# A change to a kernel

A Trainium2 kernel in Tile for eight cores. Each change is traced through the code before it is run; then its result is given, and at the end why.

## The inputs

From the reference program:

~~~python
kernel_name = 'mk_prb_d2_jaxref_r4_662963'
~~~

The reference program's inputs, by name, type and shape, before any split over the cores:

~~~text
L0_attn_x: bfloat16 [8, 512, 256]
L0_attn_w_down_q: bfloat16 [128, 256]
L0_attn_w_down_kv: bfloat16 [128, 256]
L0_attn_w_up_q: bfloat16 [1024, 128]
L0_attn_w_up_k: bfloat16 [1024, 128]
L0_attn_w_up_v: bfloat16 [1024, 128]
L0_attn_w_out: bfloat16 [256, 1024]
L0_attn_ln_scale: bfloat16 [256]
L0_attn_ln_bias: bfloat16 [256]
L0_ffn_w1: bfloat16 [1024, 256]
L0_ffn_b1: bfloat16 [1024]
L0_ffn_w2: bfloat16 [256, 1024]
L0_ffn_b2: bfloat16 [256]
L1_attn_Wq: bfloat16 [256, 256]
L1_attn_Wk: bfloat16 [256, 256]
L1_attn_Wv: bfloat16 [256, 256]
L1_attn_Wo: bfloat16 [256, 256]
L1_ffn_Wg: bfloat16 [256, 8]
L1_ffn_bg: bfloat16 [8]
L1_ffn_W1: bfloat16 [8, 256, 1024]
L1_ffn_b1: bfloat16 [8, 1024]
L1_ffn_W2: bfloat16 [8, 1024, 256]
L1_ffn_b2: bfloat16 [8, 256]
~~~

## The kernel

This version passes the check below.

~~~python
import numpy as np
import concourse.bass as bass
from concourse import mybir
F32 = mybir.dt.float32
F32R = mybir.dt.float32r
BF = mybir.dt.bfloat16
FH = mybir.dt.float16
A = mybir.AluOpType
AF = mybir.ActivationFunctionType
AX = mybir.AxisListType.X
S, D, H, DH, NP = 512, 256, 16, 64, 8
EPS = 1e-5
def input_shard_spec():
    return {"L0_attn_x": (("core_a", "core_b", "hbm"), None, None)}
def _rope_tables():
    inv = 1.0 / 10000.0 ** (np.arange(0, 64, 2, dtype=np.float32) / 64)
    fr = np.outer(np.arange(S, dtype=np.float32), inv)
    cos = np.concatenate([np.cos(fr), np.cos(fr)], -1)[:, ::2].T
    sin = np.concatenate([np.sin(fr), np.sin(fr)], -1)[:, ::2].T
    ct = np.concatenate([cos] * 4, 0)
    st = np.concatenate([-sin, sin, -sin, sin], 0)
    return ct.astype(np.float32), st.astype(np.float32)
def kernel(tc, ins, outs):
    nc = tc.nc
    ACT, DVE, POOL, PE = nc.scalar, nc.vector, nc.gpsimd, nc.tensor
    ct_np, st_np = _rope_tables()
    rope_d = nc.inline_tensor(np.stack([ct_np, st_np], 1))
    ident_d = nc.inline_tensor(np.eye(128, dtype=np.float32))
    bdm = np.zeros((128, 4, 17), np.float32)
    for h in range(4):
        bdm[32 * h : 32 * h + 32, h] = 1
    tri = (np.arange(128)[:, None] <= np.arange(128)[None, :]).astype(np.float32)
    mask_d = nc.inline_tensor(np.concatenate([bdm.reshape(128, 68), tri], 1))
    pi = np.arange(128)
    ohm = np.zeros((128, 512), np.float32)
    ohm[:, 0:128] = pi[:, None] % 16 == pi[None, :] % 16
    ohm[:, 128:256] = pi[:, None] < pi[None, :]
    ohm[:, 256:320] = (pi[:, None] // 16 == (np.arange(64) % 8)[None, :])
    ohm[:, 320:352] = 512 * (np.arange(32) % 8)[None, :] + 1
    route_d = nc.inline_tensor(ohm)
    iota_d = nc.inline_tensor(np.broadcast_to(np.arange(512, dtype=np.float16), (128, 512)).copy())
    from contextlib import ExitStack
    with ExitStack() as es:
        cp = es.enter_context(tc.sbuf_pool(name="const", bufs=1))
        l0_es = es.enter_context(ExitStack())
        lp = l0_es.enter_context(tc.sbuf_pool(name="l0", bufs=1))
        early_es = l0_es.enter_context(ExitStack())
        ep = early_es.enter_context(tc.sbuf_pool(name="early", bufs=1))
        ps2 = es.enter_context(tc.psum_pool(name="ps2", bufs=2))
        ps1 = es.enter_context(tc.psum_pool(name="ps1", bufs=2))
        psS = es.enter_context(tc.psum_pool(name="psS", bufs=2))
        def P2(name="p2"):
            return ps2.tile([128, 2, 512], F32, name="p2")
        def P1(shape=None, dt=F32):
            return ps1.tile(shape or [128, 512], dt, name="p1")
        alt = [0]
        def PA(shape=None, dt=F32):
            alt[0] ^= 1
            return P1(shape, dt) if alt[0] else PS(shape, dt)
        def PS(shape=None, dt=F32):
            return psS.tile(shape or [128, 512], dt, name="s")
        def sb(shape, dt, name):
            return cp.tile(shape, dt, name=name)
        def l0(shape, dt, name, **kw):
            return lp.tile(shape, dt, name=name, **kw)
        def el(shape, dt, name):
            return ep.tile(shape, dt, name=name)
        flip = [0]
        def evac(out, in_, eng=None):
            if eng is None:
                flip[0] ^= 1
                eng = "v" if flip[0] else "s"
            if eng == "v":
                DVE.tensor_copy(out, in_)
            else:
                ACT.copy(out, in_)
        xb = el([128, 4, D], BF, "xb")
        nc.sync.dma_start(out=xb[:], in_=ins["L0_attn_x"][0].rearrange("(t p) d -> p t d", p=128))
        identf = sb([128, 128], F32, "identf")
        nc.scalar.dma_start(out=identf[:], in_=ident_d[:, :])
        wdn = el([128, 2, D], BF, "wdn")
        nc.scalar.dma_start(out=wdn[:, 0, :], in_=ins["L0_attn_w_down_q"][:, :])
        nc.scalar.dma_start(out=wdn[:, 1, :], in_=ins["L0_attn_w_down_kv"][:, :])
        vec = el([128, 128], BF, "vec")
        nc.scalar.dma_start(out=vec[0:64, :], in_=ins["L1_ffn_b1"][:, :].rearrange("e (f p) -> (e f) p", p=128))
        nc.scalar.dma_start(out=vec[64:72, :], in_=ins["L0_ffn_b1"][:].rearrange("(f p) -> f p", p=128))
        nc.scalar.dma_start(out=vec[72:74, :], in_=ins["L0_attn_ln_scale"][:].rearrange("(f p) -> f p", p=128))
        nc.scalar.dma_start(out=vec[74:76, :], in_=ins["L0_attn_ln_bias"][:].rearrange("(f p) -> f p", p=128))
        wup = []
        for nm in ("q", "k", "v"):
            t = el([128, 8, 128], BF, "wup" + nm)
            nc.sync.dma_start(out=t[:], in_=ins["L0_attn_w_up_" + nm][:, :].rearrange("(a p) c -> p a c", p=128))
            wup.append(t)
        rope = l0([128, 2, S], F32, "rope")
        nc.sync.dma_start(out=rope[:], in_=rope_d[:, :, :])
        w1 = el([128, 8, D], BF, "w1")
        nc.sync.dma_start(out=w1[:], in_=ins["L0_ffn_w1"][:, :].rearrange("(a p) d -> p a d", p=128))
        w2 = el([128, 2, 1024], BF, "w2")
        nc.sync.dma_start(out=w2[:], in_=ins["L0_ffn_w2"][:, :].rearrange("(a p) d -> p a d", p=128))
        wout = el([128, 2, 1024], BF, "wout")
        nc.sync.dma_start(out=wout[:], in_=ins["L0_attn_w_out"][:, :].rearrange("(a p) d -> p a d", p=128))
        b2row = sb([1, D], BF, "b2row")
        nc.sync.dma_start(out=b2row[:], in_=ins["L0_ffn_b2"][:].rearrange("(o d) -> o d", o=1))
        wl1 = sb([128, 4, 2, D], BF, "wl1")
        for i, nm in enumerate(("Wq", "Wk", "Wv", "Wo")):
            nc.sync.dma_start(out=wl1[:, i], in_=ins["L1_attn_" + nm][:, :].rearrange("(a p) d -> p a d", p=128))
        wg = sb([128, 2, 8], BF, "wg")
        nc.sync.dma_start(out=wg[:], in_=ins["L1_ffn_Wg"][:, :].rearrange("(a p) e -> p a e", p=128))
        bgr = sb([1, 8], BF, "bgr")
        nc.sync.dma_start(out=bgr[:], in_=ins["L1_ffn_bg"][:].rearrange("(o d) -> o d", o=1))
        b2e = sb([8, D], BF, "b2e")
        nc.sync.dma_start(out=b2e[:], in_=ins["L1_ffn_b2"][:, :])
        masks = sb([128, 196], F32, "masks")
        nc.sync.dma_start(out=masks[:], in_=mask_d[:, :])
        route = sb([128, 512], F32, "route")
        nc.sync.dma_start(out=route[:], in_=route_d[:, :])
        iota = sb([128, 512], FH, "iota")
        nc.sync.dma_start(out=iota[:], in_=iota_d[:, :])
        W1 = sb([128, 8, 2, 1024], BF, "W1")
        W2 = sb([128, 8, 8, D], BF, "W2")
        for e in range(8):
            nc.sync.dma_start(out=W1[:, e], in_=ins["L1_ffn_W1"][e].rearrange("(a p) f -> p a f", p=128))
            nc.sync.dma_start(out=W2[:, e], in_=ins["L1_ffn_W2"][e].rearrange("(a p) d -> p a d", p=128))
        identb = sb([128, 128], BF, "identb")
        ACT.copy(identb[:], identf[:])
        identh = sb([128, 128], FH, "identh")
        POOL.tensor_copy(identh[:], identf[:])
        onesb = sb([1, 128], BF, "onesb")
        POOL.memset(onesb[:], 1.0)
        onesf = sb([1, 128], F32, "onesf")
        POOL.memset(onesf[:], 1.0)
        vaug = l0([128, 4, H, 65], BF, "vaug")
        POOL.memset(vaug[:, :, :, 64:65], 1.0)
        mhalf = sb([128, 4], F32, "mhalf")
        POOL.memset(mhalf[:], -0.5)
        st6 = sb([128, 4, 6], F32, "st6")
        mv = sb([128, 4, 2], F32, "mv")
        for t in range(4):
            DVE.bn_stats(st6[:, t], xb[:, t])
            DVE.bn_aggr(mv[:, t], st6[:, t])
        ve = sb([128, 4], F32, "ve")
        r1 = sb([128, 4], F32, "r1")
        r2 = sb([128, 4], F32, "r2")
        DVE.tensor_scalar(ve[:], mv[:, :, 1], EPS, None, op0=A.add)
        POOL.tensor_tensor(r1[:], ve[:], mhalf[:], op=A.pow)
        DVE.tensor_tensor(r2[:], r1[:], r1[:], op=A.mult)
        DVE.tensor_tensor(r2[:], r2[:], mv[:, :, 1], op=A.mult)
        DVE.tensor_scalar(r2[:], r2[:], EPS, None, op0=A.add)
        POOL.tensor_tensor(r2[:], r2[:], mhalf[:], op=A.pow)
        xn = el([128, 4, D], F32, "xn")
        xnh = el([128, 4, D], FH, "xnh")
        xh = el([128, 4, D], F32, "xh")
        xr = sb([128, 4, D], F32, "xr")
        for t in range(4):
            DVE.tensor_scalar(xn[:, t], xb[:, t], mv[:, t, 0:1], r1[:, t : t + 1], op0=A.subtract, op1=A.mult)
            DVE.tensor_scalar(xh[:, t], xn[:, t], r2[:, t : t + 1], None, op0=A.mult)
        vecp = PA([128, 128], BF)
        PE.transpose(vecp[:, 0:76], vec[0:76, :], identb[0:76, 0:76])
        vecT = sb([128, 76], F32, "vecT")
        ACT.copy(vecT[:], vecp[:, 0:76])
        hT = el([128, 2, S], F32, "hT")
        for k in range(2):
            p = PA()
            for t in range(4):
                PE.transpose(p[:, t * 128 : t * 128 + 128], xh[:, t, k * 128 : k * 128 + 128], identf[:])
            ACT.activation(hT[:, k], p[:], AF.Identity, scale=vecT[:, 72 + k : 73 + k], bias=vecT[:, 74 + k : 75 + k])
        wdT = el([128, 2, 2, 128], F32, "wdT")
        p = PA([128, 512], BF)
        for i in range(2):
            for k in range(2):
                PE.transpose(p[:, (2 * i + k) * 128 : (2 * i + k) * 128 + 128], wdn[:, i, k * 128 : k * 128 + 128], identb[:])
        DVE.tensor_copy(wdT[:], p[:].rearrange("p (a b c) -> p a b c", a=2, b=2))
        cT = []
        for i in range(2):
            p = PA()
            for k in range(2):
                PE.matmul(p[:], lhsT=wdT[:, i, k], rhs=hT[:, k], start=k == 0, stop=k == 1)
            c = l0([128, S], F32R, f"cT{i}")
            ACT.copy(c[:], p[:])
            cT.append(c)
        wuT = []
        for i in range(2):
            t = l0([128, 2, H, 2, 32], F32R, f"wuT{i}")
            for half in range(2):
                p = PA([128, 512], BF)
                for a in range(4):
                    PE.transpose(p[:, a * 128 : a * 128 + 128], wup[i][:, half * 4 + a, :], identb[:])
                pv = p[:].rearrange("p (h j two) -> p h two j", h=8, two=2)
                DVE.tensor_copy(t[:, 0, half * 8 : half * 8 + 8], pv)
                ACT.copy(t[:, 1, half * 8 : half * 8 + 8, 0], pv[:, :, 1])
                ACT.copy(t[:, 1, half * 8 : half * 8 + 8, 1], pv[:, :, 0])
            wuT.append(t)
        wvT = el([128, 1024], F32R, "wvT")
        for half in range(2):
            p = PA([128, 512], BF)
            for a in range(4):
                PE.transpose(p[:, a * 128 : a * 128 + 128], wup[2][:, half * 4 + a, :], identb[:])
            ACT.copy(wvT[:, half * 512 : half * 512 + 512], p[:])
        for t in range(4):
            p = P2()
            for half in range(2):
                PE.matmul(p[:, half], lhsT=cT[1][:, t * 128 : t * 128 + 128], rhs=wvT[:, half * 512 : half * 512 + 512], start=True, stop=True)
            ACT.copy(vaug[:, t, :, 0:64], p[:].rearrange("p a (h d) -> p (a h) d", d=64))
        xnT = el([128, 2, S], FH, "xnT")
        for t in range(4):
            POOL.tensor_copy(xnh[:, t], xn[:, t])
            POOL.tensor_tensor(xr[:, t], xn[:, t], xb[:, t], op=A.add)
        for k in range(2):
            p = PA([128, 512], FH)
            for t in range(4):
                PE.transpose(p[:, t * 128 : t * 128 + 128], xnh[:, t, k * 128 : k * 128 + 128], identh[:])
            ACT.copy(xnT[:, k], p[:])
        qk = [[None] * NP, [None] * NP]
        def make_qk(pr, i):
            src = []
            ts = []
            for v in range(2):
                p = P1()
                PE.matmul(p[:], lhsT=wuT[i][:, v, 2 * pr : 2 * pr + 2], rhs=cT[i][:], start=True, stop=True)
                t = l0([128, S], F32, "t%d%d" % (i, v), bufs=2 - i)
                if i == 0:
                    DVE.tensor_tensor(t[:], p[:], rope[:, v], op=A.mult)
                else:
                    ACT.copy(t[:], p[:])
                    POOL.tensor_tensor(t[:], t[:], rope[:, v], op=A.mult)
                ts.append(t)
            r = l0([128, S], F32R, "qk%d" % i, bufs=3)
            POOL.tensor_tensor(r[:], ts[0][:], ts[1][:], op=A.add)
            qk[i][pr] = r
        make_qk(0, 1)
        make_qk(0, 0)
        a1 = sb([128, 8], F32, "a1")
        DVE.tensor_reduce(a1[:], w1[:], axis=AX, op=A.add, apply_absolute_value=True)
        DVE.tensor_scalar(a1[:], a1[:], 1.0 / 256, None, op0=A.mult)
        s1 = w1
        ACT.sign(w1[:], w1[:])
        s2 = el([128, 2, 1024], FH, "s2")
        ACT.sign(s2[:], w2[:])
        a2 = sb([128, 2], F32, "a2")
        DVE.tensor_reduce(a2[:], w2[:], axis=AX, op=A.add, apply_absolute_value=True)
        DVE.tensor_scalar(a2[:], a2[:], 1.0 / 1024, None, op0=A.mult)
        for k in range(2):
            DVE.tensor_scalar(s2[:, k], s2[:, k], a2[:, k : k + 1], None, op0=A.mult)
        s1T = el([128, 2, 1024], FH, "s1T")
        for k in range(2):
            for half in range(2):
                p = PA([128, 512], BF)
                for a in range(4):
                    PE.transpose(p[:, a * 128 : a * 128 + 128], s1[:, half * 4 + a, k * 128 : k * 128 + 128], identb[:])
                evac(s1T[:, k, half * 512 : half * 512 + 512], p[:])
        s2T = l0([128, 8, D], FH, "s2T")
        woT = l0([128, 8, D], FH, "woT")
        for f in range(0, 8, 2):
            p = PA([128, 512], FH)
            for j in range(2):
                for k in range(2):
                    PE.transpose(p[:, (2 * j + k) * 128 : (2 * j + k) * 128 + 128], s2[:, k, (f + j) * 128 : (f + j) * 128 + 128], identh[:])
            evac(s2T[:, f : f + 2], p[:].rearrange("p (a b) -> p a b", a=2))
            p = PA([128, 512], BF)
            for j in range(2):
                for k in range(2):
                    PE.transpose(p[:, (2 * j + k) * 128 : (2 * j + k) * 128 + 128], wout[:, k, (f + j) * 128 : (f + j) * 128 + 128], identb[:])
            evac(woT[:, f : f + 2], p[:].rearrange("p (a b) -> p a b", a=2))
        gT = l0([128, 8, S], FH, "gT")
        for f in range(8):
            p = PA()
            for k in range(2):
                PE.matmul(p[:], lhsT=s1T[:, k, f * 128 : f * 128 + 128], rhs=xnT[:, k], start=k == 0, stop=k == 1)
            ACT.activation(gT[:, f], p[:], AF.Gelu, scale=a1[:, f : f + 1], bias=vecT[:, 64 + f : 65 + f])
        early_es.close()
        wp = l0_es.enter_context(tc.sbuf_pool(name="late", bufs=1, reuse_waits="tile"))
        M = l0([128, NP, 4, 2], BF, "M")
        o_sb = wp.tile([128, 4, 1024], FH, name="o_sb")
        PTs = {}
        def do_s(pr, u):
            qt, hh = divmod(u, 2)
            q, k = qk[0][pr], qk[1][pr]
            p = PS()
            PE.matmul(p[:], lhsT=q[64 * hh : 64 * hh + 64, qt * 128 : qt * 128 + 128], rhs=k[64 * hh : 64 * hh + 64, :], start=True, stop=True)
            DVE.tensor_reduce(M[:, pr, qt, hh : hh + 1], p[:], axis=AX, op=A.max, negate=True)
        def do_t(pr, kt):
            q, k = qk[0][pr], qk[1][pr]
            p = P2()
            for hh in range(2):
                PE.matmul(p[:, hh], lhsT=k[64 * hh : 64 * hh + 64, kt * 128 : kt * 128 + 128], rhs=q[64 * hh : 64 * hh + 64, :], start=True, stop=False)
            for hh in range(2):
                for qt in range(4):
                    PE.matmul(p[:, hh, qt * 128 : qt * 128 + 128], lhsT=M[:, pr, qt, hh : hh + 1].to_broadcast([128, 128]), rhs=identb[:], start=False, stop=qt == 3)
            e = wp.tile([128, 2, S], BF, name="PT", bufs=8)
            ACT.activation(e[:], p[:], AF.Exp, scale=0.125)
            PTs[pr, kt] = e
        def do_pv(pr, hh):
            h = 2 * pr + hh
            p = P1([128, 4, 65])
            for qt in range(4):
                for kt in range(4):
                    PE.matmul(p[:, qt], lhsT=PTs[pr, kt][:, hh, qt * 128 : qt * 128 + 128], rhs=vaug[:, kt, h], start=kt == 0, stop=kt == 3)
            rc = wp.tile([128, 4], F32, name="rc", bufs=4)
            DVE.reciprocal(rc[:], p[:, :, 64])
            if hh == 0:
                DVE.tensor_tensor(o_sb[:, :, h * 64 : h * 64 + 64], p[:, :, 0:64], rc[:].unsqueeze(2).to_broadcast([128, 4, 64]), op=A.mult)
            else:
                for qt in range(4):
                    ACT.activation(o_sb[:, qt, h * 64 : h * 64 + 64], p[:, qt, 0:64], AF.Copy, scale=rc[:, qt : qt + 1])
        make_qk(1, 1)
        make_qk(1, 0)
        for u in range(8):
            do_s(0, u)
        for pr in range(NP + 1):
            for u in range(4):
                if pr < NP:
                    do_t(pr, u)
                if pr + 1 < NP:
                    do_s(pr + 1, 2 * u)
                    do_s(pr + 1, 2 * u + 1)
                if u < 2 and pr + 2 < NP:
                    make_qk(pr + 2, 1 - u)
                if u >= 2 and pr >= 1:
                    do_pv(pr - 1, u - 2)
        oT = wp.tile([128, 8, S], FH, name="oT")
        for f in range(8):
            p = PA([128, 512], FH)
            for t in range(4):
                PE.transpose(p[:, t * 128 : t * 128 + 128], o_sb[:, t, f * 128 : f * 128 + 128], identh[:])
            evac(oT[:, f], p[:])
        x1 = sb([128, 4, D], F32, "x1")
        mv2 = sb([128, 4, 2], F32, "mv2")
        for t in range(4):
            p = PA([128, D])
            for f in range(8):
                PE.matmul(p[:], lhsT=gT[:, f, t * 128 : t * 128 + 128], rhs=s2T[:, f], start=f == 0, stop=False)
            PE.matmul(p[:], lhsT=onesb[:], rhs=b2row[:], start=False, stop=False)
            for f in range(8):
                PE.matmul(p[:], lhsT=oT[:, f, t * 128 : t * 128 + 128], rhs=woT[:, f], start=False, stop=f == 7)
            DVE.tensor_tensor(x1[:, t], p[:], xr[:, t], op=A.add)
            DVE.bn_stats(st6[:, t], x1[:, t])
            DVE.bn_aggr(mv2[:, t], st6[:, t])
        l0_es.close()
        wp = es.enter_context(tc.sbuf_pool(name="l1", bufs=1, reuse_waits="tile"))
        lv = wp.tile([128, 4, H, 17], BF, name="lv")
        POOL.memset(lv[:, :, :, 16:17], 1.0)
        lqk = wp.tile([128, 4, 2, H, 32], BF, name="lqk")
        POOL.memset(lqk[:], 0.0)
        DVE.tensor_scalar(ve[:], mv2[:, :, 1], EPS, None, op0=A.add)
        rr = wp.tile([128, 4], F32, name="rr")
        POOL.tensor_tensor(rr[:], ve[:], mhalf[:], op=A.pow)
        y = wp.tile([128, 4, D], F32, name="y")
        for t in range(4):
            DVE.tensor_scalar(y[:, t], x1[:, t], mv2[:, t, 0:1], rr[:, t : t + 1], op0=A.subtract, op1=A.mult)
        yT = wp.tile([128, 2, S], F32, name="yT")
        yTb = wp.tile([128, 2, S], BF, name="yTb")
        for k in range(2):
            p = PA()
            for t in range(4):
                PE.transpose(p[:, t * 128 : t * 128 + 128], y[:, t, k * 128 : k * 128 + 128], identf[:])
            DVE.tensor_copy(yT[:, k], p[:])
            ACT.copy(yTb[:, k], p[:])
        wgf = wp.tile([128, 2, 8], F32, name="wgf")
        POOL.tensor_copy(wgf[:], wg[:])
        bgf = wp.tile([1, 8], F32, name="bgf")
        POOL.tensor_copy(bgf[:], bgr[:])
        sel = wp.tile([128, 4, 8], F32, name="sel")
        mx8 = wp.tile([128, 4, 8], F32, name="mx8")
        p = PA([128, 4, 8])
        for t in range(4):
            for k in range(2):
                PE.matmul(p[:, t], lhsT=yT[:, k, t * 128 : t * 128 + 128], rhs=wgf[:, k], start=k == 0, stop=False)
            PE.matmul(p[:, t], lhsT=onesf[:], rhs=bgf[:], start=False, stop=True)
        for t in range(4):
            DVE.max(mx8[:, t], p[:, t])
            DVE.tensor_scalar(sel[:, t], p[:, t], mx8[:, t, 1:2], None, op0=A.is_ge)
        selT = wp.tile([8, S], BF, name="selT")
        p = PA([8, 512])
        for t in range(4):
            PE.transpose(p[:, t * 128 : t * 128 + 128], sel[:, t], identf[:])
        DVE.tensor_copy(selT[:], p[:])
        yb = wp.tile([128, 4, D], BF, name="yb")
        POOL.tensor_copy(yb[:], y[:])
        selb = wp.tile([128, 4, 8], BF, name="selb")
        DVE.tensor_copy(selb[:], sel[:])
        trib = wp.tile([128, 128], BF, name="trib")
        POOL.tensor_copy(trib[:], route[:, 128:256])
        onesq = wp.tile([128, 128], BF, name="onesq")
        POOL.memset(onesq[:], 1.0)
        p = PA([128, 5, 8])
        for t in range(5):
            last = 3 if t == 4 else t
            for j in range(last + 1):
                tri_j = j == t
                PE.matmul(p[:, t], lhsT=(trib if tri_j else onesq)[:], rhs=selb[:, j], start=j == 0, stop=j == last)
        cnt = wp.tile([1, 8], mybir.dt.int32, name="cnt")
        DVE.tensor_scalar(cnt[:], p[0:1, 4], 1.0, None, op0=A.max)
        posm = wp.tile([128, 4, 8], F32, name="posm")
        gsl = wp.tile([128, 4, 8], F32, name="gsl")
        DVE.scalar_tensor_tensor(posm[:], p[:, 0:4], 1.0, sel[:], op0=A.add, op1=A.mult)
        DVE.tensor_scalar(posm[:], posm[:], -1.0, None, op0=A.add)
        DVE.tensor_tensor(gsl[:], p[:, 0:4], route[:, 320:352].rearrange("p (t e) -> p t e", t=4), op=A.add)
        DVE.tensor_tensor(gsl[:], gsl[:], sel[:], op=A.mult)
        top = wp.tile([128, 4, 8], F32, name="top")
        for t in range(4):
            DVE.max(top[:, t], gsl[:, t])
        bm = wp.tile([128, 2, 4, 8], F32, name="bm")
        DVE.tensor_tensor(bm[:], top[:, :, 0:2].rearrange("p t w -> p w t").unsqueeze(3).to_broadcast([128, 2, 4, 8]), route[:, 256:320].rearrange("p (w t j) -> p w t j", w=2, t=4), op=A.mult)
        p = PA([128, 64])
        PE.matmul(p[:], lhsT=route[:, 0:128], rhs=bm[:].rearrange("p w t j -> p (w t j)"), start=True, stop=True)
        idx = wp.tile([128, 64], mybir.dt.uint16, name="idx")
        DVE.tensor_scalar(idx[:], p[:], 2.0, -2.0, op0=A.mult, op1=A.add)
        ybuf = wp.tile([128, 4096, 2], BF, name="ybuf")
        DVE.memset(ybuf[:], 0.0)
        shp = {}
        for eng, key in ((PE, "pe"), (ACT, "act"), (DVE, "dve")):
            for e in range(8):
                n = eng.value_load(cnt[0:1, e : e + 1], min_val=1, max_val=512)
                regs = [eng.shape_register(e)]
                pats = [[(1, n)]]
                if key != "pe":
                    regs += [eng.shape_register(8 + e), eng.shape_register(16 + e)]
                    pats += [[(1, n), (512, 2)], [(2, n), (1, 2)]]
                eng.move_shape(regs, pats)
                shp[key, e] = regs
        wl1T = wp.tile([128, 2, 1024], BF, name="wl1T")
        for k in range(2):
            for half in range(2):
                p = PA([128, 512], BF)
                for j in range(2):
                    for a in range(2):
                        PE.transpose(p[:, (2 * j + a) * 128 : (2 * j + a) * 128 + 128], wl1[:, 2 * half + j, a, k * 128 : k * 128 + 128], identb[:])
                evac(wl1T[:, k, half * 512 : half * 512 + 512], p[:])
        for t in range(4):
            p = P2()
            for k in range(2):
                PE.matmul(p[:, 0], lhsT=yTb[:, k, t * 128 : t * 128 + 128], rhs=wl1T[:, k, 0:512], start=k == 0, stop=k == 1)
            for k in range(2):
                PE.matmul(p[:, 1, 0:256], lhsT=yTb[:, k, t * 128 : t * 128 + 128], rhs=wl1T[:, k, 512:768], start=k == 0, stop=k == 1)
            m = wp.tile([128, 512], F32, name="elm", bufs=2)
            ACT.activation(m[:], p[:, 0], AF.Relu, scale=-1.0)
            ACT.activation(m[:], m[:], AF.Exp, scale=-1.0)
            DVE.scalar_tensor_tensor(lqk[:, t, :, :, 0:16].rearrange("p a h d -> p (a h) d"), p[:, 0].rearrange("p (h d) -> p h d", d=16), 0.0, m[:].rearrange("p (h d) -> p h d", d=16), op0=A.max, op1=A.add)
            ACT.copy(lv[:, t, :, 0:16], p[:, 1, 0:256].rearrange("p (h d) -> p h d", d=16))
        lT = wp.tile([128, 2, 4, S], BF, name="lT")
        for i in range(2):
            for g in range(4):
                p = PA([128, 512], BF)
                for t in range(4):
                    PE.transpose(p[:, t * 128 : t * 128 + 128], lqk[:, t, i, 4 * g : 4 * g + 4], identb[:])
                evac(lT[:, i, g], p[:])
        bd = wp.tile([128, 3, 4, 68], BF, name="bd")
        bdf = wp.tile([128, 2, 4, 68], F32, name="bdf")
        bdmask = masks[:, 0:68].unsqueeze(1).to_broadcast([128, 4, 68])
        for c in range(3):
            p = PA([128, 4, 68])
            for g in range(4):
                PE.matmul(p[:, g], lhsT=lqk[:, c, 1, 4 * g : 4 * g + 4], rhs=lv[:, c, 4 * g : 4 * g + 4], start=True, stop=True)
            if c == 0:
                DVE.tensor_tensor(bdf[:, 0], p[:], bdmask, op=A.mult)
                POOL.tensor_copy(bd[:, 0], bdf[:, 0])
            else:
                tmp = wp.tile([128, 4, 68], F32, name="bdt", bufs=2)
                DVE.tensor_tensor(tmp[:], p[:], bdmask, op=A.mult)
                POOL.tensor_tensor(bdf[:, c % 2], tmp[:], bdf[:, (c + 1) % 2], op=A.add)
                POOL.tensor_copy(bd[:, c], bdf[:, c % 2])
        AT = wp.tile([128, 4, 4, 4, 128], BF, name="AT")
        trim = masks[:, 68:196].unsqueeze(1).to_broadcast([128, 4, 128])
        for g in range(4):
            for hp in range(2):
                p = P2()
                for c in range(4):
                    for hh in range(2):
                        b = 32 * (2 * hp + hh)
                        PE.matmul(p[:, hh, c * 128 : c * 128 + 128], lhsT=lT[b : b + 32, 1, g, c * 128 : c * 128 + 128], rhs=lT[b : b + 32, 0, g, c * 128 : c * 128 + 128], start=True, stop=True, tile_position=(b, 0))
                for hh in range(2):
                    DVE.tensor_tensor(AT[:, g, 2 * hp + hh], p[:, hh].rearrange("p (c t) -> p c t", c=4), trim, op=A.mult)
        lo = wp.tile([128, 4, D], BF, name="lo")
        for c in range(4):
            p = PA([128, H, 17])
            for g in range(4):
                if c:
                    PE.matmul(p[:, 4 * g : 4 * g + 4], lhsT=lT[:, 0, g, c * 128 : c * 128 + 128], rhs=bd[:, c - 1, g], start=True, stop=False)
                for hh in range(4):
                    PE.matmul(p[:, 4 * g + hh], lhsT=AT[:, g, hh, c], rhs=lv[:, c, 4 * g + hh], start=c == 0, stop=c == 0 or hh == 3)
            dn = wp.tile([128, H], F32, name="dn", bufs=2)
            DVE.tensor_scalar(dn[:], p[:, :, 16], 1e-6, None, op0=A.max)
            DVE.reciprocal(dn[:], dn[:])
            DVE.tensor_tensor(lo[:, c].rearrange("p (h d) -> p h d", d=16), p[:, :, 0:16], dn[:].unsqueeze(2).to_broadcast([128, H, 16]), op=A.mult)
        loT = wp.tile([128, 2, S], BF, name="loT")
        for k in range(2):
            p = PA([128, 512], BF)
            for t in range(4):
                PE.transpose(p[:, t * 128 : t * 128 + 128], lo[:, t, k * 128 : k * 128 + 128], identb[:])
            evac(loT[:, k], p[:])
        acc = wp.tile([128, 4, D], F32, name="acc")
        for t in range(4):
            p = PA([128, D])
            for k in range(2):
                PE.matmul(p[:], lhsT=loT[:, k, t * 128 : t * 128 + 128], rhs=wl1T[:, k, 768:1024], start=k == 0, stop=False)
            PE.matmul(p[:], lhsT=selT[:, t * 128 : t * 128 + 128], rhs=b2e[:], start=False, stop=True)
            DVE.tensor_tensor(acc[:, t], p[:], x1[:, t], op=A.add)
        ob = wp.tile([128, 4, D], BF, name="ob")
        for e in range(8):
            rp = shp["pe", e][0]
            rd = shp["dve", e]
            ra = shp["act", e]
            selm = wp.tile([128, 4, S], BF, name="selm", bufs=2)
            for t in range(4):
                DVE.tensor_scalar(selm[:, t].shape_from_register(rd[0]), iota[:].shape_from_register(rd[0]), posm[:, t, e : e + 1], None, op0=A.is_equal)
            pg = P2()
            for k in range(2):
                for t in range(4):
                    PE.matmul(pg[:, k].shape_from_register(rp), lhsT=yb[:, t, k * 128 : k * 128 + 128], rhs=selm[:, t].shape_from_register(rp), start=t == 0, stop=t == 3)
            xg = wp.tile([128, 2, S], BF, name="xg", bufs=2)
            ACT.activation(xg[:].shape_from_register(ra[1]), pg[:].shape_from_register(ra[1]), AF.Copy)
            hTe = wp.tile([128, 8, S], BF, name="hTe", bufs=2)
            for f in range(8):
                p = PA()
                for k in range(2):
                    PE.matmul(p[:].shape_from_register(rp), lhsT=W1[:, e, k, f * 128 : f * 128 + 128], rhs=xg[:, k].shape_from_register(rp), start=k == 0, stop=k == 1)
                bias = vecT[:, 8 * e + f : 8 * e + f + 1]
                if f % 2:
                    ACT.activation(hTe[:, f].shape_from_register(ra[0]), p[:].shape_from_register(ra[0]), AF.Relu, bias=bias)
                else:
                    DVE.tensor_scalar(hTe[:, f].shape_from_register(rd[0]), p[:].shape_from_register(rd[0]), bias, 0.0, op0=A.add, op1=A.max)
            py = P2()
            for k in range(2):
                for f in range(8):
                    PE.matmul(py[:, k].shape_from_register(rp), lhsT=W2[:, e, f, k * 128 : k * 128 + 128], rhs=hTe[:, f].shape_from_register(rp), start=f == 0, stop=f == 7)
            yslots = ybuf[:, 512 * e : 512 * e + 512]
            DVE.tensor_copy(yslots.rearrange("p s k -> p k s").shape_from_register(rd[2]), py[:].shape_from_register(rd[1]))
        gth = []
        for w in range(2):
            g = wp.tile([128, S, 2], BF, name="gth%d" % w)
            POOL.indirect_copy(g[:], ybuf[:], idx[:, 32 * w : 32 * w + 32], i_know_this_is_slow=True)
            gth.append(g)
        for t in range(4):
            p = PA([128, D])
            for k in range(2):
                for w in range(2):
                    PE.matmul(p[:, k * 128 : k * 128 + 128], lhsT=gth[w][:, t * 128 : t * 128 + 128, k], rhs=identb[:], start=w == 0, stop=w == 1)
            DVE.tensor_tensor(ob[:, t], p[:], acc[:, t], op=A.add)
        every = W1[:, 0:4].rearrange("p a b (t d) -> p (a b) t d", t=4)
        with tc.collective(replica_groups=[list(range(8))], shared_outs=[W1[:, 0:4]], sems=1) as cc:
            (recv,) = cc.sems
            cc.remote_dma_broadcast_einops(every.rearrange("p r t d -> p r (t d)"), ob[:].rearrange("p t d -> p (t d)"), remote_sem=recv, repeat="R p f -> S p R f")
            cc.wait_inc(recv, 16, acquire=[W1[:, 0:4]])
        for r in range(8):
            eng = (nc.sync, nc.scalar)[r % 2]
            eng.dma_start(out=outs[0][r].rearrange("(t p) d -> p t d", p=128), in_=every[:, r])
~~~

## The check

Each version is built for the chip and then run in the instruction-level simulator with its race detector on. The run must end, and the outputs must be finite and agree with the reference within bounds. A version can fail by a data race, a semaphore race, a deadlock, NaN or inf, wrong values, a read of memory that it has not written, or a refusal by the build. The simulator fills memory that was never written with NaN and refuses most reads of bytes that still belong to an earlier tile. Tile gives a tile its slot at its first write; tiles of one tag take their slots in the order in which the code first writes them, while other ready work may be reordered; a deadlock over slots is found when the kernel is built. The race detector takes semaphore waits and drains, with what follows from them, as order. Queue order serves between TensorE's matmuls and transposes, except in the row-tile case below; on another engine it does not order a compute instruction's write after an earlier compute instruction's read, whatever the distance. It also counts as data races, when nothing orders them, two engines on one PSUM bank and 32-partition quadrant, reads included; two matmuls from different row tiles of one tiling mode into one bank and quadrant; and two Pool instructions in which different Q7 cores both read or both write the same 16 partitions, the cores being counted from each operand's start partition. A wait on an engine's compute instruction covers its earlier compute instructions. Most reads of SBUF or PSUM bytes last written under another tensor's name are refused, padding included.

## Change 1, to the kernel above

~~~diff
--- before.py
+++ after.py
@@ -36,7 +36,9 @@
     ohm[:, 0:128] = pi[:, None] % 16 == pi[None, :] % 16
     ohm[:, 128:256] = pi[:, None] < pi[None, :]
     ohm[:, 256:320] = (pi[:, None] // 16 == (np.arange(64) % 8)[None, :])
-    ohm[:, 320:352] = 512 * (np.arange(32) % 8)[None, :] + 1
+    ohm[:, 320:328] = np.arange(8)[None, :]
+    ohm[:, 328:336] = pi[:, None] + 128 * np.arange(8)[None, :]
+    ohm[:, 336:344] = 1
     route_d = nc.inline_tensor(ohm)
     iota_d = nc.inline_tensor(np.broadcast_to(np.arange(512, dtype=np.float16), (128, 512)).copy())
     from contextlib import ExitStack
@@ -366,9 +368,19 @@
             for k in range(2):
                 PE.matmul(p[:, t], lhsT=yT[:, k, t * 128 : t * 128 + 128], rhs=wgf[:, k], start=k == 0, stop=False)
             PE.matmul(p[:, t], lhsT=onesf[:], rhs=bgf[:], start=False, stop=True)
-        for t in range(4):
-            DVE.max(mx8[:, t], p[:, t])
-            DVE.tensor_scalar(sel[:, t], p[:, t], mx8[:, t, 1:2], None, op0=A.is_ge)
+        gt = wp.tile([128, 4, 8], F32, name="gt")
+        DVE.tensor_copy(gt[:], p[:])
+        ix = wp.tile([128, 4, 8], mybir.dt.uint16, name="ix")
+        ixf = wp.tile([128, 4, 2], F32, name="ixf")
+        eq = wp.tile([128, 2, 4, 8], F32, name="eq")
+        for t in range(4):
+            DVE.max(mx8[:, t], gt[:, t])
+            DVE.max_index(ix[:, t], mx8[:, t], gt[:, t])
+        DVE.tensor_copy(ixf[:], ix[:, :, 0:2])
+        e8 = route[:, 320:328].unsqueeze(1).to_broadcast([128, 4, 8])
+        for w in range(2):
+            DVE.tensor_tensor(eq[:, w], e8, ixf[:, :, w : w + 1].to_broadcast([128, 4, 8]), op=A.is_equal)
+        DVE.tensor_tensor(sel[:], eq[:, 0], eq[:, 1], op=A.add)
         selT = wp.tile([8, S], BF, name="selT")
         p = PA([8, 512])
         for t in range(4):
@@ -390,34 +402,47 @@
                 PE.matmul(p[:, t], lhsT=(trib if tri_j else onesq)[:], rhs=selb[:, j], start=j == 0, stop=j == last)
         cnt = wp.tile([1, 8], mybir.dt.int32, name="cnt")
         DVE.tensor_scalar(cnt[:], p[0:1, 4], 1.0, None, op0=A.max)
+        nf = wp.tile([128, 8], F32, name="nf")
+        off = wp.tile([128, 9], F32, name="off")
+        offi = wp.tile([1, 8], mybir.dt.int32, name="offi")
+        DVE.tensor_copy(nf[:], p[:, 4])
+        DVE.memset(off[:, 0:1], 0.0)
+        DVE.tensor_tensor_scan(off[:, 1:9], route[:, 336:344], nf[:], 0.0, op0=A.mult, op1=A.add)
+        DVE.tensor_copy(offi[:], off[0:1, 0:8])
         posm = wp.tile([128, 4, 8], F32, name="posm")
         gsl = wp.tile([128, 4, 8], F32, name="gsl")
         DVE.scalar_tensor_tensor(posm[:], p[:, 0:4], 1.0, sel[:], op0=A.add, op1=A.mult)
         DVE.tensor_scalar(posm[:], posm[:], -1.0, None, op0=A.add)
-        DVE.tensor_tensor(gsl[:], p[:, 0:4], route[:, 320:352].rearrange("p (t e) -> p t e", t=4), op=A.add)
-        DVE.tensor_tensor(gsl[:], gsl[:], sel[:], op=A.mult)
-        top = wp.tile([128, 4, 8], F32, name="top")
-        for t in range(4):
-            DVE.max(top[:, t], gsl[:, t])
-        bm = wp.tile([128, 2, 4, 8], F32, name="bm")
-        DVE.tensor_tensor(bm[:], top[:, :, 0:2].rearrange("p t w -> p w t").unsqueeze(3).to_broadcast([128, 2, 4, 8]), route[:, 256:320].rearrange("p (w t j) -> p w t j", w=2, t=4), op=A.mult)
-        p = PA([128, 64])
-        PE.matmul(p[:], lhsT=route[:, 0:128], rhs=bm[:].rearrange("p w t j -> p (w t j)"), start=True, stop=True)
-        idx = wp.tile([128, 64], mybir.dt.uint16, name="idx")
-        DVE.tensor_scalar(idx[:], p[:], 2.0, -2.0, op0=A.mult, op1=A.add)
-        ybuf = wp.tile([128, 4096, 2], BF, name="ybuf")
-        DVE.memset(ybuf[:], 0.0)
+        DVE.tensor_tensor(gsl[:], p[:, 0:4], off[:, 0:8].unsqueeze(1).to_broadcast([128, 4, 8]), op=A.add)
+        slots = wp.tile([128, 2, 4], F32, name="slots")
+        slotb = wp.tile([128, 2, 4], FH, name="slotb")
+        for w in range(2):
+            DVE.tensor_tensor(eq[:, w], eq[:, w], gsl[:], op=A.mult)
+        DVE.tensor_reduce(slots[:], eq[:], axis=AX, op=A.add)
+        DVE.tensor_copy(slotb[:], slots[:])
         shp = {}
         for eng, key in ((PE, "pe"), (ACT, "act"), (DVE, "dve")):
             for e in range(8):
                 n = eng.value_load(cnt[0:1, e : e + 1], min_val=1, max_val=512)
                 regs = [eng.shape_register(e)]
                 pats = [[(1, n)]]
-                if key != "pe":
-                    regs += [eng.shape_register(8 + e), eng.shape_register(16 + e)]
-                    pats += [[(1, n), (512, 2)], [(2, n), (1, 2)]]
+                if key == "act":
+                    regs += [eng.shape_register(8 + e)]
+                    pats += [[(1, n), (512, 2)]]
                 eng.move_shape(regs, pats)
                 shp[key, e] = regs
+        offr = [DVE.value_load(offi[0:1, e : e + 1], min_val=0, max_val=1024) for e in range(8)]
+        sbc = wp.tile([128, 2, S], FH, name="sbc")
+        p = PA([128, 2, S], FH)
+        for w in range(2):
+            for t in range(4):
+                PE.transpose(p[:, w, t * 128 : t * 128 + 128], slotb[:, w, t : t + 1].to_broadcast([128, 128]), identh[:])
+        DVE.tensor_copy(sbc[:], p[:])
+        ssel = wp.tile([128, 8, S], FH, name="ssel")
+        for c in range(8):
+            sq = wp.tile([128, 2, S], FH, name="sq", bufs=1)
+            DVE.tensor_scalar(sq[:], sbc[:], route[:, 328 + c : 329 + c], None, op0=A.is_equal)
+            (POOL if c % 2 else DVE).tensor_tensor(ssel[:, c], sq[:, 0], sq[:, 1], op=A.add)
         wl1T = wp.tile([128, 2, 1024], BF, name="wl1T")
         for k in range(2):
             for half in range(2):
@@ -496,11 +521,15 @@
             PE.matmul(p[:], lhsT=selT[:, t * 128 : t * 128 + 128], rhs=b2e[:], start=False, stop=True)
             DVE.tensor_tensor(acc[:, t], p[:], x1[:, t], op=A.add)
         ob = wp.tile([128, 4, D], BF, name="ob")
+        ytmp = [wp.tile([128, 2, 512], FH, name="ytmp%d" % i) for i in range(2)]
+        for i in range(2):
+            POOL.memset(ytmp[i][:], 0.0)
+        yT2 = wp.tile([128, 2, 1536], FH, name="yT2")
         for e in range(8):
             rp = shp["pe", e][0]
             rd = shp["dve", e]
             ra = shp["act", e]
-            selm = wp.tile([128, 4, S], BF, name="selm", bufs=2)
+            selm = wp.tile([128, 4, S], BF, name="selm", bufs=1)
             for t in range(4):
                 DVE.tensor_scalar(selm[:, t].shape_from_register(rd[0]), iota[:].shape_from_register(rd[0]), posm[:, t, e : e + 1], None, op0=A.is_equal)
             pg = P2()
@@ -523,18 +552,19 @@
             for k in range(2):
                 for f in range(8):
                     PE.matmul(py[:, k].shape_from_register(rp), lhsT=W2[:, e, f, k * 128 : k * 128 + 128], rhs=hTe[:, f].shape_from_register(rp), start=f == 0, stop=f == 7)
-            yslots = ybuf[:, 512 * e : 512 * e + 512]
-            DVE.tensor_copy(yslots.rearrange("p s k -> p k s").shape_from_register(rd[2]), py[:].shape_from_register(rd[1]))
-        gth = []
-        for w in range(2):
-            g = wp.tile([128, S, 2], BF, name="gth%d" % w)
-            POOL.indirect_copy(g[:], ybuf[:], idx[:, 32 * w : 32 * w + 32], i_know_this_is_slow=True)
-            gth.append(g)
+            yt = ytmp[e % 2]
+            ACT.activation(yt[:].shape_from_register(ra[1]), py[:].shape_from_register(ra[1]), AF.Copy)
+            DVE.tensor_copy(yT2[:, :, bass.ds(offr[e], 512)], yt[:])
+        ysl = wp.tile([128, 8, D], FH, name="ysl")
+        for c in range(8):
+            p = PA([128, D], FH)
+            for k in range(2):
+                PE.transpose(p[:, k * 128 : k * 128 + 128], yT2[:, k, c * 128 : c * 128 + 128], identh[:])
+            DVE.tensor_copy(ysl[:, c], p[:])
         for t in range(4):
             p = PA([128, D])
-            for k in range(2):
-                for w in range(2):
-                    PE.matmul(p[:, k * 128 : k * 128 + 128], lhsT=gth[w][:, t * 128 : t * 128 + 128, k], rhs=identb[:], start=w == 0, stop=w == 1)
+            for c in range(8):
+                PE.matmul(p[:], lhsT=ssel[:, c, t * 128 : t * 128 + 128], rhs=ysl[:, c], start=c == 0, stop=c == 7)
             DVE.tensor_tensor(ob[:, t], p[:], acc[:, t], op=A.add)
         every = W1[:, 0:4].rearrange("p a b (t d) -> p (a b) t d", t=4)
         with tc.collective(replica_groups=[list(range(8))], shared_outs=[W1[:, 0:4]], sems=1) as cc:
~~~

### Trace

1. Hunks, in order.
 - `ohm`: columns 320:328 = 0..7, 328:336 = p+128c, 336:344 = 1.
 - Gate: `gt`, `ix`, `ixf`, `eq`; `sel` now comes from top-2 indices.
 - Slots: `nf`, `off`, `offi`, `slots`, `slotb`; `top`, `bm`, `idx`, `ybuf` and one PA tile removed.
 - Registers: DVE keeps one shape register per expert, ACT two; `offr` holds eight DVE values.
 - `sbc` (one PSUM bank), `ssel`, `sq` (bufs=1).
 - `ytmp0/1`, `yT2`; `selm` goes to bufs=1.
 - Expert tail: ACT evacuates `py`, DVE copies at a register offset; `indirect_copy` is replaced by transposes into `ysl` and an 8-step matmul.

2. Constants. The remaining uses of `route` are 128:256, 320:328, 328:336 and 336:344, all written into `ohm` and loaded by one DMA. Columns 0:128 and 256:320 lose their readers, which is harmless.

3. Gate. `gt` is copied whole from PSUM. For each t, `DVE.max` gives eight sorted values and `max_index` eight uint16 indices from [128,8] SBUF operands at partition 0. `ixf` takes the first two. With indices 5 and 2, `eq[:,0]` is one at e=5, `eq[:,1]` at e=2, and `sel` is their sum. Do ties break it? The old `is_ge` could select three experts; the index form selects two provided equal values yield distinct indices, which the Trainium skill does not say. For float32 gate scores an exact tie at rank two is improbable.

4. Counts. In `p[:, t]`, j<t uses `onesq` and j==t uses strict `trib`, so it is the number of earlier tokens per expert. Column 4 uses `onesq` for j=0..3, so every partition holds the total. `nf` is therefore valid on all 128 partitions.

5. Scan. `off[:,0:1]` is zeroed, then the state is 1*state + nf. With counts 120,130,... `off` = 0,120,250,... and off[8]=1024. `offi` reads `off[0:1, 0:8]`, all written. Both scan inputs are SBUF at quadrant 0. Does `cnt`'s max(.,1) disagree with `off`, which uses the raw count? For an empty expert n=1 and one junk column lands at off[e]; the next expert starts at the same off and overwrites it. If expert 7 is empty its window is 1024..1535, never read.

6. Slots. `gsl = p[:,0:4] + off`: one PSUM input, one SBUF input, legal. `eq[:,w]*gsl` is in place on equal ranges, after `sel` has read `eq`; Tile tracks that. The reduction over e leaves one slot in 0..1023 as [128,2,4]. fp16 is exact through 2048, so `slotb` loses nothing.

7. Broadcast transpose. `PA([128, 2, S], FH)` is 2*512*2 = 2048 bytes, exactly one bank. Eight transposes of `slotb[:, w, t:t+1].to_broadcast([128,128])` give out[i,j] = slot of token j on every partition i. Output dtype matches input, runs are 128 even elements on 4-byte starts, so the paired 2-byte writes land right. The step-0 operand is inside the allowed column-step range if it is the stationary one. Nothing accumulates there, so repeated bit clearing in the bank does no damage.

8. `ssel`. For c=0, partition p compares with p; for c=7 with p+896. The two w planes never match the same slot for one token, as the experts differ. Odd c adds on Pool, even on DVE. `sq` has one buffer: c=1's Pool read must end before c=2's write, and Tile's release of the tile carries that wait. The next tile's writer depends only on those readers, so no cycle arises. Pool touches SBUF only.

9. PSUM order. One PA tile was removed and one added before `wl1T`, so parity is unchanged there. The counts tile is drained by DVE reads placed before the next PA use in the same tag. After the experts there are eight more PA tiles, each drained by one DVE copy. No held set exceeds two per tag.

10. Expert tail. `ra[1]` is [(1,n),(512,2)], matching `ytmp` [128,2,512] and `py` [128,2,512]. `py` holds n written columns per k and ACT reads precisely those. DVE then reads all 512 columns of `yt`: are columns n..511 written? `POOL.memset(ytmp[i][:], 0.0)` wrote them under that name; for e≥2 they hold zeros or finite values of expert e-2. Index `rd[1]` and `rd[2]` no longer exist; the only remaining DVE uses are `rd[0]`.

11. `yT2` by trips. e=0 writes 0..511; e=1 writes 120..631; a middle e=4 at perhaps 500 writes 500..1011; e=7 at 1024-n7 writes past 1023. Since n_e ≤ 512, each window starts inside or right at the end of the previous one, so 0..1023 is covered. Later windows start at off[e]+n_e or above, so valid columns survive when the writes keep order. They are DVE writes to one tile with a register offset; Tile tracks write-after-write, and a register offset must be taken over its range. The upper bound 1024+512 = 1536 equals the tile. A 2-byte start is element aligned.

12. Combine. The transpose of `yT2[:, k, c*128...]` puts slots on partitions, d on columns; `ysl[:, c]` is 256 wide. The matmul sums ssel[slot,token]*ysl[slot,d] over c=0..7, i.e. the two expert outputs, unweighted as before. fp16 on both sides is finer than the former bf16; range overflow would need outputs above 65504, unlikely.

13. Space, new l1, in bytes, small tiles rounded to 32. Removed: 16384+4096+4096+512 = 25088. Added: 672 small, plus 2048+8192+2048+4096+6144+4096 = 26624. The `const` pool sums to 85248. The l1 pool sums to 125920 (main parts: `AT` 16384, `hTe` 16384, `ssel` 8192, `lT` 8192, `lqk` 8192, `yT2` 6144). Total 211168 against 212992. Is the true limit a little lower? The unchanged early phase needs 85248 + 73984 (`l0`) + 52480 (`early`) = 211712, which is larger and already fits. That closes the space question.

14. Registers. Eight `offr` values stay live on DVE through the loop, on the engine that uses them. The register limit is not stated, so nothing is concluded against it. With `indirect_copy` and `ybuf` gone, no reader of `idx` or `ybuf` remains. The collective over `W1[:, 0:4]` is untouched; `ob` is still fully written before the broadcast.

15. Weighing. No fault was followed to failure. The riskiest access is `yT2[:, :, bass.ds(offr[e], 512)]`, closed by bounds `max_val=1024` with a 1536 tile and by DVE writes in expert order tracked on one tile. Remaining doubt lies in builder handling of the dynamic slice and `max_index`. The forecast is a pass.

Verdict before the run: it passes the check (chance of passing: 81 in 100).

### Result

The version passed the check.

## Why change 1 passed

A near version read memory that it had not written, or went out of bounds:

~~~text
concourse.bass_interp.WorkerFailure: Worker process crashed during simulation: 1 (exit code 1), 2 (exit code 1), 3 (exit code 1), 4 (exit code 1), 5 (exit code 1), 6 (exit code 1), 7 (exit code 1), 8 (exit code 1)
Worker 1 raised RuntimeError: Attempt to read data for psum tensor p2_2704 (id: 247) accessed memory that's potentially conflicting with
- p2_2511 (line 55, id: 227)
(The other workers' errors are in this exception's `raised`, and on stderr.)
~~~

From that version to this one:

~~~diff
--- before.py
+++ after.py
@@ -428,9 +428,9 @@
                 pats = [[(1, n)]]
                 if key == "act":
-                    regs += [eng.shape_register(8 + e), eng.shape_register(16 + e)]
-                    pats += [[(1, n), (512, 2)], [(1, n), (1536, 2)]]
+                    regs += [eng.shape_register(8 + e)]
+                    pats += [[(1, n), (512, 2)]]
                 eng.move_shape(regs, pats)
                 shp[key, e] = regs
-        offr = [ACT.value_load(offi[0:1, e : e + 1], min_val=0, max_val=1024) for e in range(8)]
+        offr = [DVE.value_load(offi[0:1, e : e + 1], min_val=0, max_val=1024) for e in range(8)]
         sbc = wp.tile([128, 2, S], FH, name="sbc")
         p = PA([128, 2, S], FH)
@@ -522,4 +522,7 @@
             DVE.tensor_tensor(acc[:, t], p[:], x1[:, t], op=A.add)
         ob = wp.tile([128, 4, D], BF, name="ob")
+        ytmp = [wp.tile([128, 2, 512], FH, name="ytmp%d" % i) for i in range(2)]
+        for i in range(2):
+            POOL.memset(ytmp[i][:], 0.0)
         yT2 = wp.tile([128, 2, 1536], FH, name="yT2")
         for e in range(8):
@@ -527,5 +530,5 @@
             rd = shp["dve", e]
             ra = shp["act", e]
-            selm = wp.tile([128, 4, S], BF, name="selm", bufs=2)
+            selm = wp.tile([128, 4, S], BF, name="selm", bufs=1)
             for t in range(4):
                 DVE.tensor_scalar(selm[:, t].shape_from_register(rd[0]), iota[:].shape_from_register(rd[0]), posm[:, t, e : e + 1], None, op0=A.is_equal)
@@ -550,5 +553,7 @@
                 for f in range(8):
                     PE.matmul(py[:, k].shape_from_register(rp), lhsT=W2[:, e, f, k * 128 : k * 128 + 128], rhs=hTe[:, f].shape_from_register(rp), start=f == 0, stop=f == 7)
-            ACT.activation(yT2[:, :, bass.ds(offr[e], 512)], py[:], AF.Copy)
+            yt = ytmp[e % 2]
+            ACT.activation(yt[:].shape_from_register(ra[1]), py[:].shape_from_register(ra[1]), AF.Copy)
+            DVE.tensor_copy(yT2[:, :, bass.ds(offr[e], 512)], yt[:])
         ysl = wp.tile([128, 8, D], FH, name="ysl")
         for c in range(8):
~~~

The place most easily broken is the evacuation of `py`. Its matmuls write `py[:, k].shape_from_register(rp)`, only the first n columns per bank, while the packed write into `yT2` is always 512 wide, at a register offset, so its windows overlap.

The near version joined both widths in `ACT.activation(yT2[:, :, bass.ds(offr[e], 512)], py[:], AF.Copy)`. That reads all 512 columns per bank. Columns n..511 still belong to an earlier tile of the same tag, and the message says so: `p2_2704` conflicts with `p2_2511`. The pair is printed. That `p2_2704` is a `py` follows from the printed difference: this is the only read of a P2 tile that it changes, and every other read of a P2 tile stands unchanged in the version that passed. The deciding rule comes from the check and the message: most reads of bytes still belonging to an earlier tile are refused, this one among them.

Here `ACT.activation(yt[:].shape_from_register(ra[1]), py[:].shape_from_register(ra[1]), AF.Copy)` stops at n. The 512-wide read moves to SBUF, where `POOL.memset(ytmp[i][:], 0.0)` wrote every column under that tile's name. Stale tails in `yt` are overwritten by the next expert's window or fall past column 1023, which no transpose reads. The original kernel bounded its read with `py[:].shape_from_register(rd[1])`.

On a chip. No chip run of this version is shown, and a pass in the simulator leaves that open.

The trace in hindsight. The forecast was right. Step 10 decided it: ACT reads only the n written columns, and the memset covers the rest of `yt`. Step 11 supplies the companion fact that valid columns survive. That the tails do not survive follows from the same starts, though the step does not say it: the next window begins at off[e]+n_e and is itself 512 wide.

Two false details, both harmless. Step 10, "zeros or finite values of expert e-2": at e=4 columns from n2 up to a larger n0 hold expert 0. Step 5, "one junk column lands at off[e]": the DVE copy lands 512, one of them fresh.

The byte totals in step 13 recount exactly: 85248, 125920, 211168 and 211712. The pass settles, for the simulator, the dynamic slice and the eight live `offr` values. Behaviour of `max_index` on ties was left open in step 3, and no printed run shows a tie.

To carry over. When a register-bounded PSUM result is evacuated into a fixed-width window, check that the PSUM read keeps the matmul's register shape, and that any wider read takes place from a buffer fully written beforehand.
